# A change to a kernel

A Trainium2 kernel in raw Bass for eight cores. Each change is traced through the code before it is run; then its result is given, and at the end why.

## The inputs

From the reference program:

~~~python
kernel_name = 'mk_decoder_postln_d2_seqx_r8_5637a0'
~~~

The reference program's inputs, by name, type and shape, before any split over the cores:

~~~text
x: float32 [32, 64, 128]
ctx_1024: float32 [32, 64, 128]
mask_BxS2_bf1: bool [32, 64]
L0_attn_Wq: float32 [128, 128]
L0_attn_bq: float32 [128]
L0_attn_Wk: float32 [128, 128]
L0_attn_bk: float32 [128]
L0_attn_Wv: float32 [128, 128]
L0_attn_bv: float32 [128]
L0_xattn_Wq: float32 [128, 128]
L0_xattn_bq: float32 [128]
L0_xattn_Wk: float32 [128, 128]
L0_xattn_bk: float32 [128]
L0_xattn_Wv: float32 [128, 128]
L0_xattn_bv: float32 [128]
L0_xattn_Wo: float32 [128, 128]
L0_xattn_bo: float32 [128]
L0_ffn_Wq: float32 [128, 128]
L0_ffn_bq: float32 [128]
L0_ffn_Wk: float32 [128, 128]
L0_ffn_bk: float32 [128]
L0_ffn_Wv: float32 [128, 128]
L0_ffn_bv: float32 [128]
L0_ffn_Wo: float32 [128, 128]
L0_ffn_bo: float32 [128]
L0_ffn_Wg: float32 [128, 8]
L0_ffn_bg: float32 [8]
L0_ffn_W1: float32 [8, 128, 512]
L0_ffn_b1: float32 [8, 512]
L0_ffn_W2: float32 [8, 512, 128]
L0_ffn_b2: float32 [8, 128]
L1_attn_w_qkv: float32 [128, 384]
L1_attn_b_qkv: float32 [384]
L1_attn_w_out: float32 [128, 128]
L1_attn_b_out: float32 [128]
L1_xattn_Wq: float32 [128, 128]
L1_xattn_bq: float32 [128]
L1_xattn_Wk: float32 [128, 128]
L1_xattn_bk: float32 [128]
L1_xattn_Wv: float32 [128, 128]
L1_xattn_bv: float32 [128]
L1_xattn_Wo: float32 [128, 128]
L1_xattn_bo: float32 [128]
L1_xattn_g0: float32 [128]
L1_xattn_b0: float32 [128]
L1_xattn_g1: float32 [128]
L1_xattn_b1: float32 [128]
L1_ffn_router_w: float32 [8, 128]
L1_ffn_w_gate: float32 [8, 256, 128]
L1_ffn_w_up: float32 [8, 256, 128]
L1_ffn_w_down: float32 [8, 128, 256]
~~~

## The kernel

This version passes the check below. Parts that the changes do not touch are left out, as marked.

~~~python
from contextlib import ExitStack
import concourse.bass as bass
from concourse import mybir
F32 = mybir.dt.float32
F16 = mybir.dt.float16
BF16 = mybir.dt.bfloat16
U8 = mybir.dt.uint8
ALU = mybir.AluOpType
ACT = mybir.ActivationFunctionType
AX = mybir.AxisListType.X
P = 128
D = 128
SEQ = 64
BATCH = 32
CORES = 8
CORE_SEQS = BATCH // CORES
TOKENS = CORE_SEQS * SEQ
TILES = TOKENS // P
PAIR = P // SEQ
HEADS = 16
HD = D // HEADS
GROUPS = 4
GH = HEADS // GROUPS
HALF = HEADS // 2 * SEQ
VW = HD + 1
E = 8
D0 = 512 // P
F1 = 256 // P
INNER = (D0, F1)
BANK = 512
RING = 4
HIDDEN = 6
Y_RING = (2, 4)
BIASES, BIASED = 8, 3
LAG = 4
EPS = 1e-5
MHA_SCALE = float(HD) ** -0.5
ONE_SCALE = float(D) ** -0.5
ROPE_SCALE = 0.125
MASKED = -1e8
ATT = [["0q", "0k", "0v", "row 0v"],
# ... lines 42 to 45 left out
def att_width(name):
    return E if "gate" in name else D
W_OF = {}
W_PARTS = [0]
for part in ATT:
    at = W_PARTS[-1]
# ... lines 52 to 55 left out
W_ATT = W_PARTS[-1]
# ... lines 57 to 61 left out
W_MIX = W_DN1 + E * F1 * D
LOAD, PART = 2048, 512
COLS = ["0q", "0k", "0q partner", "0k partner", "m0k", "m2k", "m0q", "m1q", "m2q", "1q", "1k", "m1k", "m0v", "m1v"]
C_OF = {name: n for n, name in enumerate(COLS)}
C_B1 = len(COLS)
N_COLS = C_B1 + E * D0
K_ID, K_ROPE, K_BLOCK, K_GROUP = 0, P, P + SEQ, P + SEQ + GH
K_SIGN = K_GROUP + GROUPS
K_IOTA = K_SIGN + 1
K_ROPE_Q = K_IOTA + E
N_CONST = K_ROPE_Q + SEQ
H_X, H_CONST = 0, TOKENS
H_COLS = H_CONST + N_CONST
N_HEAD = H_COLS + N_COLS
CLOCK = {"start": (5, 0), "x0T": (1, 1), "v0": (2, 2), "o0": (1, 1), "v2ctx": (3, 3), "xT": (1, 1), "q": (1, 1), "m0.o": (0, 2),
         "m1.o": (0, 2), "m2.o": (0, 6), "oT": (1, 1), "m0.w": (1, 5), "m1.w": (1, 5), "v1": (4, 1), "o1": (1, 1), "w1": (1, 1),
         "zT": (1, 1), "m2.w": (0, 4), "x6T": (1, 1), "y": (3, 3), "s": (4, 0), "att0": (0, 0), "m2.y": (5, 0), "lb": (6, 0)}
class Signal:
    def __init__(self, sem, steps, inc=1):
        self.sem, self.steps, self.inc, self.given = sem, list(steps), inc, 0
        self.value = {x: (n + 1) * inc for n, x in enumerate(self.steps)}
        assert len(self.value) == len(self.steps)
    def after(self, step):
        return self.sem, self.value[step]
    def done(self, step):
        assert self.steps[self.given] == step, (self.steps[self.given], step)
        self.given += 1
        return self.sem, self.inc
def tensor_steps():
    first = ["x0T", "qk0", "v0", "ctxT", "s0", "kctx", "pT0", "o0", "v2ctx"]
    heads = {m: [f"m{m}.xT", f"m{m}.q", f"m{m}.s0", f"m{m}.s1", f"m{m}.pT0", f"m{m}.pT1", f"m{m}.o", f"m{m}.oT", f"m{m}.w"]
             for m in range(3)}
    heads[1].insert(2, "m1.kv")
    heads[2].insert(2, "m2.qt")
    second = ["x2T", "qk1", "v1", "s1", "pT1", "o1", "w1", "zT", "g0", "gT", "gb"]
    return first + heads[0] + second + heads[1] + heads[2] + ["x6T", "g1"]
def q_by_scalar(m, i):
    return m == 1 or i == 1
def by_head(i, hb):
    return i == 0 and hb == 0
def pt1_by_scalar(m, i):
    return m == 2 or i == 0
def scalar_steps(i):
    first = ["x0T", "ctxT", "p0", "k2", "pT0"]
    heads = {m: [f"m{m}.xT"] + [f"m{m}.q"] * q_by_scalar(m, i) + [f"m{m}.p0"] + [f"m{m}.p1", f"m{m}.pt0"] + [f"m{m}.pt1"] * pt1_by_scalar(m, i)
             + [f"m{m}.oT"] for m in range(3)}
    norm = {n: [f"{n}.ln", f"{n}.rstd"] for n in ("l0", "l1", "l2", "l3")}
    second = ["x2T", "q1", "p1", "pT1", "o1", "zT", "z16", "g0", "gT"]
    return (first + norm["l0"] + heads[0] + norm["l1"] + second + norm["l2"] + heads[1] + norm["l3"] + heads[2]
            + ["gelu", "x16", "x6T"])
def vector_steps(i):
    def norm(n, pool=False, affine=False):
        return [f"{n}.stats", f"{n}.var"] + [f"{n}.ve"] * pool + [f"{n}.a"] * affine + [n]
    first = ["q0", "k0", "v0", "nm0", "k0ctx", "vctx", "rec0", "y0"]
    heads = {m: [f"m{m}.q"] * (not q_by_scalar(m, i)) + ["m1.kbd", "m1.v"] * (m == 1) + ["m2.qt"] * (m == 2)
             + [f"m{m}.mx0"] + [f"m{m}.sc0"] * (not by_head(i, 0)) + [f"m{m}.mx1", f"m{m}.sc1"] + [f"m{m}.pt1"] * (not pt1_by_scalar(m, i))
             + [f"m{m}.den", f"m{m}.o"] + ["m2.oq"] * (m == 2) for m in range(3)}
    second = ["k1", "v1", "xb", "nm1", "rec1", "z", "z16", "gnm", "grec", "gates0", "yx", "yb"]
    return (first + norm("l0") + ["v2ctx"] + heads[0] + norm("l1") + second + norm("l2") + heads[1] + norm("l3")
            + heads[2] + norm("la", True, True) + ["m2.shift", "m2.y"] + norm("lb", True, True) + norm("l4", True)
            + ["x16"] + norm("l5", True))
def pool_steps():
    return ["k0", "k2", "la", "lb", "l4", "l5"]
def build(nc, t):
    ctx = ExitStack()
    with ctx:
        def sb(name, shape, dt=F32):
            return ctx.enter_context(nc.sbuf_tensor(name, shape, dt))
        def sem(name):
            return ctx.enter_context(nc.semaphore(name))
# ... lines 132 to 141 left out
        qcol = sb("qcol", [P, 3])
# ... lines 143 to 151 left out
        xT = sb("xT", [P, TILES, P])
        ctxT = sb("ctxT", [P, TILES, P])
        k0T = sb("k0T", [P, TILES, P])
        k2T = sb("k2T", [P, TILES, P])
        qT = sb("qT", [P, TILES, P])
        qz = sb("qz", [P, TILES, GROUPS, P])
        kT = sb("kT", [P, TILES, P])
        kbd = [sb(f"kbd{m}", [P, TILES, GH, P]) for m in range(3)]
        vpad = [sb(f"vpad{m}", [P, TILES, PAIR, HEADS // 2, 2, VW]) for m in range(3)]
        v1 = sb("v1", [SEQ, TILES, PAIR, D])
        probs = sb("probs", [P, TILES, 2, HALF])
        pt = sb("pt", [P, TILES, 2, HALF])
        p1 = sb("p1", [P, TILES, SEQ])
        p1T = sb("p1T", [SEQ, TILES, P])
        oT = sb("oT", [P, TILES, P])
        os_ = sb("os", [P, TILES, HEADS, HD])
        qt = sb("qt", [P, TILES, D])
        mx = sb("mx", [P, TILES, 2, HEADS // 2])
# ... lines 170 to 183 left out
        banks = {x: [ctx.enter_context(nc.psum_tensor(f"bank_{x}{i}", [P, BANK], F32)) for i in range(TILES)] for x in "abcx"}
# ... lines 185 to 190 left out
        wmix_hi_in = [sem(f"wmix_hi_in{n}") for n in loads]
        filled, rotated, masked, idle_filled = sem("filled"), sem("rotated"), sem("masked"), sem("idle_filled")
        wmix_lo = Signal(sem("wmix_lo"), parts)
        pe_did = [Signal(sem(f"tensor_did{i}"), tensor_steps()) for i in range(TILES)]
        act_did = [Signal(sem(f"scalar_did{i}"), scalar_steps(i)) for i in range(TILES)]
        dve_did = [Signal(sem(f"vector_did{i}"), vector_steps(i)) for i in range(TILES)]
        pool_did = [Signal(sem(f"pool_did{i}"), pool_steps()) for i in range(TILES)]
# ... lines 198 to 214 left out
        def h32_after(c):
            return (h32_by_vector if c in h32_by_vector.value else h32_by_scalar).after(c)
        def lo_after(c):
            return (lo_by_v if c in lo_by_v.value else lo_by_pool).after(c)
        def used_after(c):
            f, n = c
            return h_used.after(c) if c in h_used.value else y_full.after((f, n // INNER[f]))
        def lockstep(chain):
            live = [chain(i) for i in range(TILES)]
            while live:
                live = [c for c in live if next(c, "ended") != "ended"]
        xs = head[:, H_X:H_X + TOKENS].rearrange("p (t d) -> p t d", t=TILES)
        kc = head[:, H_CONST:H_CONST + N_CONST]
        cols = head[:, H_COLS:H_COLS + N_COLS]
        def weight(name):
            return watt[:, W_OF[name]:W_OF[name] + att_width(name)]
        def parity(ap, u):
            return ap.rearrange("p (j u i) -> p u j i", u=2, i=HD)[:, u]
        def row(name):
            return weight("row " + name)
        def col(name):
            return cols[:, C_OF[name]:C_OF[name] + 1]
        def at_bank(x, i, a=0, n=P):
            return banks[x][i][:, a:a + n]
        def scores(i, hb):
            return banks["ab"[hb]][i][:].rearrange("p (h k) -> p h k", k=SEQ)
        def attended(i):
            return at_bank("b", i, 0, HEADS * VW).rearrange("p (h w) -> p h w", h=HEADS)
        def up_bank(n):
            return banks["ab"[n % 2]][n % RING // 2]
        def y_bank(f, e):
            n = e % Y_RING[f]
            return banks["x"][n][:, 0:TOKENS] if n < 2 else banks["c"][n - 2][:, TOKENS:2 * TOKENS]
        def by_seq(ap):
            return ap.rearrange("p (s k) -> p s k", s=PAIR)
        def blocks(ap):
            return ap.unsqueeze(1).broadcast_to([P, GH, P])
        block_mask = kc[:, K_BLOCK:K_BLOCK + GH].unsqueeze(2).broadcast_to([P, GH, P])
        group_mask = kc[:, K_GROUP:K_GROUP + GROUPS].unsqueeze(2).broadcast_to([P, GROUPS, P])
        @block.sync
        def _(sp):
            sp.dma_start(head[:], t["head"]).then_inc(head_in, 16)
            sp.dma_start(cs[:].rearrange("p t d -> p (t d)"), t["ctx"]).then_inc(ctx_in, 16)
            at = slice(W_PARTS[1], W_PARTS[2])
            sp.dma_start(watt[:, at], t["watt"][:, at]).then_inc(watt_in[1], 16)
            sp.dma_start(b2[:], t["b2"]).then_inc(b2_in, 16)
            for n in loads:
                if n == W_GA1 // LOAD:
                    sp.wait_ge(wmix_hi_in[loads[W_GA1 // LOAD - 1]], 16)
                sp.dma_start(wmix32[:, n * LOAD:(n + 1) * LOAD], t["wmix"][:, n * LOAD:(n + 1) * LOAD]).then_inc(wmix32_in[n], 16)
            for i in range(TILES):
                sp.wait_ge(*dve_did[i].after("l5"))
                sp.dma_start(t["out"][i * P:(i + 1) * P], xs[:, i]).then_inc(stored, 16)
            sp.wait_ge(stored, 16 * TILES)
        @block.tensor
        def _(pe):
            mm = nc.tensor.matmul
            def transpose(out, src, n=P):
                return nc.tensor.transpose(out, src, kc[0:n, K_ID:K_ID + n])
            def prod3(out, left, right, first=True, last=True, check=False):
                mm(out, left(0), right(0), start=first, stop=False, skip_group_check=check)
                mm(out, left(0), right(1), start=False, stop=False, skip_group_check=check)
                return mm(out, left(1), right(0), start=False, stop=last, skip_group_check=check)
            def keep_clock(step, i, x="a"):
                for _ in range(CLOCK[step][i]):
                    mm(banks[x][i][:], idle[:, 0:P], idle[:], start=True, stop=True)
            def project(out, name, src):
                return mm(out, weight(name), src, start=True, stop=True)
            def with_bias(out, name):
                mm(out, first_row[:], row(name), start=True, stop=False)
            def project_tokens(out, src, name):
                return mm(out, src, weight(name), start=True, stop=True)
            def values_of(out, name, src):
                for b in range(PAIR):
                    for u in range(2):
                        last = mm(out[64 * u:64 * u + 64, b * 64:(b + 1) * 64], src[:, b * SEQ:(b + 1) * SEQ], parity(weight(name), u),
                                  start=True, stop=True)
                return last
            def single(i, a):
# ... lines 294 to 335 left out
                if a == 0:
                    pe.wait_ge(*act_did[i].after("k2"))
                    values_of(at_bank("c", i, 2 * P), "m2v", k2T[:, i]).then_inc(*pe_did[i].done("v2ctx"))
                    keep_clock("v2ctx", i)
                else:
                    pe.wait_ge(*act_did[i].after("o1"))
                    project_tokens(at_bank("c", i), oT[:, i], "1o").then_inc(*pe_did[i].done("w1"))
                    keep_clock("w1", i)
                yield
            def mha(i, m, normed):
                pe.wait_ge(*dve_did[i].after(normed))
                transpose(at_bank("x", i), xs[:, i]).then_inc(*pe_did[i].done(f"m{m}.xT"))
                keep_clock("xT", i)
                yield
                pe.wait_ge(*act_did[i].after(f"m{m}.xT"))
                project(at_bank("x", i, P), f"m{m}q", xT[:, i]).then_inc(*pe_did[i].done(f"m{m}.q"))
                if m == 1:
                    project(at_bank("c", i), "m1k", xT[:, i])
                    values_of(at_bank("c", i, P), "m1v", xT[:, i]).then_inc(*pe_did[i].done("m1.kv"))
                if m == 2:
                    mm(at_bank("c", i), xT[:, i], weight("m2q"), start=True, stop=True).then_inc(*pe_did[i].done("m2.qt"))
                keep_clock("q", i)
                if m == 0:
                    pe.wait_ge(masked, 4)
                    pe.wait_ge(*dve_did[i].after("vctx"))
# ... lines 361 to 363 left out
                            mm(banks["ab"[hb]][i][at, :], first_row16[:], amask[:, i, at].unsqueeze(1).broadcast_to([P, HEADS // 2, SEQ]),
                               start=True, stop=False, skip_group_check=True)
                yield
                pe.wait_ge(*(act_did if q_by_scalar(m, i) else dve_did)[i].after(f"m{m}.q"))
                pe.wait_ge(*(dve_did[i].after("m1.kbd") if m == 1 else pool_did[i].after(f"k{m}")))
                for g in range(GROUPS):
                    for b in range(PAIR):
                        at = slice(b * SEQ, (b + 1) * SEQ)
                        out = at_bank("ab"[g // 2], i, g % 2 * 256, 256)[at]
                        last = mm(out, qz[:, i, g, at], kbd[m][:, i, :, at], start=m > 0, stop=m > 0 or g % 2 == 1, skip_group_check=m == 0)
                    if g % 2:
                        last.then_inc(*pe_did[i].done(f"m{m}.s{g // 2}"))
                yield
                def transposed(hb):
                    pe.wait_ge(*act_did[i].after(f"m{m}.p{hb}"))
                    for j in range(4):
                        last = transpose(at_bank("ca"[hb], i, j * P), probs[:, i, hb, j * P:(j + 1) * P])
                    last.then_inc(*pe_did[i].done(f"m{m}.pT{hb}"))
                def attend(hb):
                    pe.wait_ge(*(dve_did if hb and not pt1_by_scalar(m, i) else act_did)[i].after(f"m{m}.pt{hb}"))
                    for j in range(4):
                        for b in range(PAIR):
                            last = mm(at_bank("b", i, (4 * hb + j) * 2 * VW, 2 * VW)[64 * b:64 * b + 64], pt[:, i, hb, j * P + b * SEQ:j * P + (b + 1) * SEQ],
                                      vpad[m][:, i, b, 4 * hb + j].rearrange("p u w -> p (u w)"), start=True, stop=True)
                    if hb == 1:
                        last.then_inc(*pe_did[i].done(f"m{m}.o"))
                        keep_clock(f"m{m}.o", i)
                transposed(0)
                if i == 0:
                    keep_clock("s", i, "x")
                    for j in range(TILES):
                        with_bias(at_bank("x", j, 2 * P), f"m{m}o")
                        if m < 2:
                            mm(at_bank("x", j, 2 * P), xT[:, j], kc[:, K_ID:K_ID + P], start=False, stop=False)
                else:
                    yield
                transposed(1)
                yield
                attend(0)
                keep_clock("att0", i, "c")
                if i == 0:
                    yield
                attend(1)
                yield
                pe.wait_ge(*dve_did[i].after("la" if m == 2 else f"m{m}.o"))
                transpose(at_bank("c", i), zs[:, i] if m == 2 else os_[:, i].rearrange("p h d -> p (h d)")).then_inc(*pe_did[i].done(f"m{m}.oT"))
                keep_clock("oT", i)
                if m < 2:
                    yield
                pe.wait_ge(*act_did[i].after(f"m{m}.oT"))
                mm(at_bank("x", i, 2 * P), oT[:, i], weight(f"m{m}o"), start=False, stop=True).then_inc(*pe_did[i].done(f"m{m}.w"))
                keep_clock(f"m{m}.w", i)
                yield
# ... lines 417 to 442 left out
            def gate_biases(i):
                pe.wait_ge(*dve_did[i].after("gates0"))
                transpose(at_bank("c", i, 3 * P)[0:E], gates[:, 0, i]).then_inc(*pe_did[i].done("gT"))
                yield
            def add_gate_biases(i):
                pe.wait_ge(*act_did[i].after("gT"))
                pe.wait_ge(b2_in, 16)
                mm(at_bank("c", i), gatesT[:, i], b2[:], start=True, stop=True).then_inc(*pe_did[i].done("gb"))
                yield
            def before_mixture1(i):
                pe.wait_ge(watt_in[3], 16)
                yield from mha(i, 1, "l2")
                yield from mha(i, 2, "l3")
                if i == 0:
                    for step in ("m2.y", "lb"):
                        pe.wait_ge(*dve_did[i].after(step))
                        keep_clock(step, i)
                pe.wait_ge(*dve_did[i].after("l4"))
                transpose(at_bank("x", i), xs[:, i]).then_inc(*pe_did[i].done("x6T"))
                keep_clock("x6T", i)
                yield
            def gate_scores(i):
                pe.wait_ge(*act_did[i].after("x6T"))
                mm(at_bank("c", i, P, E), xT[:, i], weight("gate 1"), start=True, stop=True).then_inc(*pe_did[i].done("g1"))
                yield
# ... lines 468 to 515 left out
        def _(act):
            go = nc.scalar.activation
            def copied(i, step, dst, src):
                act.wait_ge(*pe_did[i].after(step))
                go(dst, src, ACT.Copy).then_inc(*act_did[i].done(step))
            def norm(i, name):
                act.wait_ge(*dve_did[i].after(f"{name}.var"))
                go(ve[:, i], mv[:, i, 1:2], ACT.Ln, bias=eps[:]).then_inc(*act_did[i].done(f"{name}.ln"))
                act.wait_ge(*act_did[i].after(f"{name}.ln"))
                go(rstd[:, i], ve[:, i], ACT.Exp, scale=-0.5).then_inc(*act_did[i].done(f"{name}.rstd"))
                yield
            def softmax(i, a):
                act.wait_ge(*dve_did[i].after(f"nm{a}"))
                go(p1[:, i], at_bank("x", i, 3 * P, SEQ), ACT.Exp, bias=sm[:, i, 1:2],
                   accum_out=sm[:, i, 2:3]).then_inc(*act_did[i].done(f"p{a}"))
                yield
                if a == 0:
                    act.wait_ge(*pe_did[i].after("kctx"))
                    go(k2T[:, i], at_bank("c", i, P), ACT.Identity, bias=col("m2k")).then_inc(*act_did[i].done("k2"))
                copied(i, f"pT{a}", p1T[:, i], at_bank("a", i, 2 * P)[0:SEQ])
                yield
            def mha(i, m):
                copied(i, f"m{m}.xT", xT[:, i], at_bank("x", i))
                yield
                if q_by_scalar(m, i):
                    act.wait_ge(*pe_did[i].after(f"m{m}.q"))
                    act.wait_ge(rotated, 3)
                    for g in range(GROUPS):
                        at = slice(32 * g, 32 * g + 32)
                        last = go(qz[at, i, g], at_bank("x", i, P)[at], ACT.Identity, bias=qcol[at, m:m + 1], scale=MHA_SCALE)
                    last.then_inc(*act_did[i].done(f"m{m}.q"))
                yield
                def exp(hb):
                    if by_head(i, hb):
                        act.wait_ge(*dve_did[i].after(f"m{m}.mx{hb}"))
                        for h in range(HEADS // 2):
                            last = go(probs[:, i, hb, h * SEQ:(h + 1) * SEQ], scores(i, hb)[:, h], ACT.Exp, bias=mx[:, i, hb, h:h + 1])
                    else:
                        act.wait_ge(*dve_did[i].after(f"m{m}.sc{hb}"))
                        last = go(probs[:, i, hb], probs[:, i, hb], ACT.Exp)
                    last.then_inc(*act_did[i].done(f"m{m}.p{hb}"))
                exp(0)
                exp(1)
                if i:
                    yield
                act.wait_ge(*pe_did[i].after(f"m{m}.pT0"))
                go(pt[:, i, 0], banks["c"][i][:], ACT.Copy).then_inc(*act_did[i].done(f"m{m}.pt0"))
                yield
                if pt1_by_scalar(m, i):
                    act.wait_ge(*pe_did[i].after(f"m{m}.pT1"))
                    go(pt[:, i, 1], banks["a"][i][:], ACT.Copy).then_inc(*act_did[i].done(f"m{m}.pt1"))
                    if m == 2 and i == TILES - 1:
                        nc.scalar.preload_act_table_set("gelu_and_others")
                    yield
                if m == 2 and i == 0:
                    yield
                if m < 2:
                    act.wait_ge(*pe_did[i].after(f"m{m}.oT"))
                    go(oT[:, i], at_bank("c", i), ACT.Identity, bias=col(f"m{m}v")).then_inc(*act_did[i].done(f"m{m}.oT"))
                    yield
                else:
                    copied(i, f"m{m}.oT", oT[:, i], at_bank("c", i))
# ... lines 578 to 602 left out
            def gate_biases(i):
                copied(i, "gT", gatesT[:, i], at_bank("c", i, 3 * P)[0:E])
                yield
# ... lines 606 to 652 left out
            def weights(n):
                at = slice(W_PARTS[n], W_PARTS[n + 1])
                act.dma_start(watt[:, at], t["watt"][:, at]).then_inc(watt_in[n], 16)
# ... lines 656 to 666 left out
        def _(dve):
            v = nc.vector
            tt, stt = v.tensor_tensor, v.scalar_tensor_tensor
            def norm_stats(i, name, src):
                v.bn_stats(stats[:, i], src).then_inc(*dve_did[i].done(f"{name}.stats"))
                dve.wait_ge(*dve_did[i].after(f"{name}.stats"))
                v.bn_aggr(mv[:, i], stats[:, i]).then_inc(*dve_did[i].done(f"{name}.var"))
            def norm(i, name, src, pool=False, gain=None, shift=None, dst=None):
                dst = xs[:, i] if dst is None else dst
                norm_stats(i, name, src)
                if pool:
                    dve.wait_ge(*dve_did[i].after(f"{name}.var"))
                    v.tensor_scalar(ve[:, i], mv[:, i, 1:2], EPS, None, ALU.add).then_inc(*dve_did[i].done(f"{name}.ve"))
                if gain is not None:
                    dve.wait_ge(*dve_did[i].after(f"{name}.var"))
                    stt(zs[:, i], src, mv[:, i, 0:1], gain, ALU.subtract, ALU.mult).then_inc(*dve_did[i].done(f"{name}.a"))
                yield
                dve.wait_ge(*(pool_did[i].after(name) if pool else act_did[i].after(f"{name}.rstd")))
                if gain is None:
                    last = v.tensor_scalar(dst, src, mv[:, i, 0:1], rstd[:, i], ALU.subtract, ALU.mult)
                else:
                    dve.wait_ge(*dve_did[i].after(f"{name}.a"))
                    last = stt(dst, zs[:, i], rstd[:, i], shift, ALU.mult, ALU.add)
                last.then_inc(*dve_did[i].done(name))
                yield
            def place_values(i, m, src, step):
                for u in range(2):
                    at = slice(64 * u, 64 * u + 64)
                    last = v.tensor_copy(vpad[m][at, i, :, :, u, 0:HD], src[at].rearrange("p (b j d) -> p b j d", b=PAIR, d=HD))
                last.then_inc(*dve_did[i].done(step))
# ... lines 697 to 721 left out
            def mask():
                seqs = (lambda ap: ap.rearrange("p t (s k) -> p (t s) k", s=PAIR))
                dve.wait_ge(mask_in, 16)
                v.tensor_copy(kmask[:].rearrange("p t k -> p (t k)"), kmask8[:]).then_inc(masked, 1)
                dve.wait_ge(masked, 1)
                v.reduce_max(seq_any[:], seqs(kmask[:]), AX).then_inc(masked, 1)
                dve.wait_ge(masked, 2)
                tt(seqs(ctx_low[:]), seqs(kmask[:]), seq_any[:].unsqueeze(2).broadcast_to([P, TILES * PAIR, SEQ]), ALU.subtract).then_inc(masked, 1)
                dve.wait_ge(masked, 3)
                v.tensor_scalar(amask[:], ctx_low[:], -MASKED, None, ALU.mult).then_inc(masked, 1)
            def context(i):
                dve.wait_ge(masked, 4)
                dve.wait_ge(*pe_did[i].after("kctx"))
                stt(k0T[:, i], at_bank("b", i, P), col("m0k"), kmask[:, i], ALU.add, ALU.mult).then_inc(*dve_did[i].done("k0ctx"))
                dve.wait_ge(filled, 3)
                place_values(i, 0, at_bank("b", i, 2 * P), "vctx")
                yield
            def mha(i, m):
                if not q_by_scalar(m, i):
                    dve.wait_ge(*pe_did[i].after(f"m{m}.q"))
                    stt(qz[:, i], blocks(at_bank("x", i, P)), col(f"m{m}q"), group_mask, ALU.add, ALU.mult).then_inc(*dve_did[i].done(f"m{m}.q"))
                if m == 1:
                    dve.wait_ge(*pe_did[i].after("m1.kv"))
                    stt(kbd[1][:, i], blocks(at_bank("c", i)), col("m1k"), block_mask, ALU.add, ALU.mult).then_inc(*dve_did[i].done("m1.kbd"))
                    place_values(i, 1, at_bank("c", i, P), "m1.v")
                if m == 2:
                    dve.wait_ge(*pe_did[i].after("m2.qt"))
                    dve.wait_ge(rotated, 4)
                    tt(qt[:, i], at_bank("c", i), row("m2q"), ALU.add).then_inc(*dve_did[i].done("m2.qt"))
                yield
                for hb in range(2):
                    dve.wait_ge(*pe_did[i].after(f"m{m}.s{hb}"))
                    v.reduce_max(mx[:, i, hb], scores(i, hb), AX, negate=True).then_inc(*dve_did[i].done(f"m{m}.mx{hb}"))
                    if by_head(i, hb):
                        continue
                    dve.wait_ge(*dve_did[i].after(f"m{m}.mx{hb}"))
                    tt(probs[:, i, hb].rearrange("p (h k) -> p h k", k=SEQ), scores(i, hb),
                       mx[:, i, hb].unsqueeze(2).broadcast_to([P, HEADS // 2, SEQ]), ALU.add).then_inc(*dve_did[i].done(f"m{m}.sc{hb}"))
                yield
                if not pt1_by_scalar(m, i):
                    dve.wait_ge(*pe_did[i].after(f"m{m}.pT1"))
                    v.tensor_copy(pt[:, i, 1], banks["a"][i][:]).then_inc(*dve_did[i].done(f"m{m}.pt1"))
                if i or m < 2:
                    yield
                dve.wait_ge(*pe_did[i].after(f"m{m}.o"))
                v.reciprocal(rden[:, i], attended(i)[:, :, HD]).then_inc(*dve_did[i].done(f"m{m}.den"))
                dve.wait_ge(*dve_did[i].after(f"m{m}.den"))
                tt(os_[:, i], attended(i)[:, :, 0:HD], rden[:, i].unsqueeze(2).broadcast_to([P, HEADS, HD]), ALU.mult).then_inc(*dve_did[i].done(f"m{m}.o"))
                yield
            def residual(i, m, name):
                dve.wait_ge(*pe_did[i].after(f"m{m}.w"))
                yield from norm(i, name, at_bank("x", i, 2 * P))
            def before_mixture0(i):
                yield from single(i, 0)
                dve.wait_ge(*pe_did[i].after("o0"))
                stt(at_bank("x", i, 2 * P), at_bank("x", i), sm[:, i, 3:4], xs[:, i], ALU.mult, ALU.add).then_inc(*dve_did[i].done("y0"))
                dve.wait_ge(*dve_did[i].after("y0"))
                yield from norm(i, "l0", at_bank("x", i, 2 * P))
# ... lines 780 to 795 left out
            def gates0(i):
                dve.wait_ge(*act_did[i].after("g0"))
                v.reciprocal(sm[:, i, 3:4], sm[:, i, 2:3]).then_inc(*dve_did[i].done("grec"))
                dve.wait_ge(*dve_did[i].after("grec"))
                v.tensor_scalar(gates[:, 0, i], ge[:, i], sm[:, i, 3:4], None, ALU.mult).then_inc(*dve_did[i].done("gates0"))
                yield
            def residuals(i):
                tt(ys[:, i], zs[:, i], xs[:, i], ALU.add).then_inc(*dve_did[i].done("yx"))
                yield
            def add_biases(i):
                dve.wait_ge(*pe_did[i].after("gb"))
                dve.wait_ge(*y_read.after((0, BIASED - 1)))
                tt(ys[:, i], ys[:, i], at_bank("c", i), ALU.add).then_inc(*dve_did[i].done("yb"))
                yield
# ... lines 810 to 852 left out
                def spread(ap):
                    return ap.unsqueeze(2).broadcast_to([P, TILES, E])
                def first_of(vals, top, c, onehot, n):
                    tt(onehot, vals, spread(top), ALU.is_equal).then_inc(*gate_link.done(n))
                    dve.wait_ge(*gate_link.after(n))
                    stt(tmp, onehot, -float(E), iota, ALU.mult, ALU.add).then_inc(*gate_link.done(n + 1))
                    dve.wait_ge(*gate_link.after(n + 1))
                    yield
                    v.tensor_reduce(c, tmp, AX, ALU.min).then_inc(*gate_link.done(n + 2))
                    dve.wait_ge(*gate_link.after(n + 2))
                    tt(onehot, tmp, spread(c), ALU.is_equal).then_inc(*gate_link.done(n + 3))
                    dve.wait_ge(*gate_link.after(n + 3))
                    yield
# ... lines 866 to 954 left out
            def leave(i):
                dve.wait_ge(*y_read.after((1, E - 1)))
                yield from norm(i, "l5", ys[:, i], pool=True)
# ... lines 958 to 975 left out
        def _(pool):
            g = nc.gpsimd
            def split(n):
                at = slice(n * PART, (n + 1) * PART)
                pool.wait_ge(wmix32_in[n * PART // LOAD], 16)
                pool.wait_ge(wmix_hi_in[n * PART // LOAD], 16)
                g.tensor_tensor(wmix[:, 1, at], wmix32[:, at], wmix[:, 0, at], ALU.subtract).then_inc(*wmix_lo.done(n))
            def key_blocks(i, m):
                pool.wait_ge(*(act_did[i].after("k2") if m else dve_did[i].after("k0ctx")))
                g.tensor_tensor(kbd[m][:, i], blocks((k2T if m else k0T)[:, i]), block_mask, ALU.mult).then_inc(*pool_did[i].done(f"k{m}"))
            def power(i, name):
                pool.wait_ge(*dve_did[i].after(f"{name}.ve"))
                g.tensor_tensor(rstd[:, i], ve[:, i], half[:], ALU.pow).then_inc(*pool_did[i].done(name))
            def lo(f, n):
                c = (f, n)
                pool.wait_ge(*hi_done.after(c))
                pool.wait_ge(*h32_after(c))
                g.tensor_tensor(h16[:, n % HIDDEN, 1], h32[:, n % HIDDEN], h16[:, n % HIDDEN, 0], ALU.subtract).then_inc(*lo_by_pool.done(c))
            def load_hi(n):
                pool.dma_start(wmix[:, 0, n * LOAD:(n + 1) * LOAD], t["wmix"][:, n * LOAD:(n + 1) * LOAD]).then_inc(wmix_hi_in[n], 16)
            for m in range(3):
                g.memset(vpad[m][:].rearrange("p t b j u w -> p (t b j u w)"), 0.0)
            g.memset(qz[:].rearrange("p t g k -> p (t g k)"), 0.0)
            g.memset(eps[:], EPS)
            g.memset(half[:], -0.5)
            g.memset(first_row[:], 0.0)
# ... lines 1002 to 1040 left out
def _arrays(inputs):
# ... lines 1042 to 1046 left out
    bias = {"0q": f["L0_attn_bq"], "0k": f["L0_attn_bk"], "0v": f["L0_attn_bv"],
            "m1q": bqkv[0:D], "m1k": bqkv[D:2 * D], "m1v": bqkv[2 * D:], "m1o": f["L1_attn_b_out"]}
# ... lines 1049 to 1053 left out
        bias[x] = f[f"L1_xattn_{x}"]
# ... lines 1055 to 1058 left out
    def att(name):
        return np.broadcast_to(bias[name[4:]][None], (P, att_width(name))) if name.startswith("row ") else proj[name]
# ... lines 1061 to 1069 left out
    consts = np.zeros((P, N_CONST), np.float32)
# ... lines 1071 to 1076 left out
    consts[:, K_ROPE:K_ROPE + SEQ] = table.T
    consts[:, K_ROPE_Q:K_ROPE_Q + SEQ] = table.T * np.float32(ROPE_SCALE)
    consts[p, K_BLOCK + p // HD % GH] = 1
    consts[p, K_GROUP + p // (HD * GH)] = MHA_SCALE
    consts[:, K_SIGN] = np.where(p % 2 == 0, -1, 1)
    consts[:, K_IOTA:K_IOTA + E] = np.arange(E)
    mask = f["mask_BxS2_bf1"].view(np.uint8)
    shared = {"watt": watt, "wmix": wmix, "b2": f["L0_ffn_b2"]}
    def by_tile(a):
        return a.reshape(TILES, P, D).transpose(1, 0, 2).reshape(P, TOKENS)
# ... lines 1087 to 1092 left out
def kernel(**inputs):
    import numpy as np
    import concourse.bacc as bacc
    from concourse.bass_utils import run_bass_kernel_spmd
    nc = bacc.Bacc("TRN2", target_bir_lowering=False, num_devices=CORES)
    cores = [{"in_" + name: np.ascontiguousarray(a) for name, a in core.items()} for core in _arrays(inputs)]
    t = {name[3:]: nc.dram_tensor(name, a.shape, mybir.dt.from_np(a.dtype), kind="ExternalInput").ap() for name, a in cores[0].items()}
    t["out"] = nc.dram_tensor("out", (TOKENS, D), F32, kind="ExternalOutput").ap()
    build(nc, t)
    r = run_bass_kernel_spmd(nc, cores, core_ids=list(range(CORES)))
    return np.concatenate([core["out"].reshape(CORE_SEQS, SEQ, D) for core in r.results], axis=0)
~~~

## The check

Each version is built for the chip and then run in the instruction-level simulator with its race detector on. The run must end, and the outputs must be finite and agree with the reference within bounds. A version can fail by a data race, a semaphore race, a deadlock, NaN or inf, wrong values, a read of memory that it has not written, or a refusal by the build. The simulator fills memory that was never written with NaN and refuses most reads of bytes that still belong to an earlier tile.

## Change 1, to the kernel above

~~~diff
--- before.py
+++ after.py
@@ -65,17 +65,17 @@
 C_OF = {name: n for n, name in enumerate(COLS)}
 C_B1 = len(COLS)
 N_COLS = C_B1 + E * D0
-K_ID, K_ROPE, K_BLOCK, K_GROUP = 0, P, P + SEQ, P + SEQ + GH
-K_SIGN = K_GROUP + GROUPS
+K_ID, K_ROPE, K_BLOCK = 0, P, P + SEQ
+K_SIGN = K_BLOCK + GH
 K_IOTA = K_SIGN + 1
 K_ROPE_Q = K_IOTA + E
 N_CONST = K_ROPE_Q + SEQ
 H_X, H_CONST = 0, TOKENS
 H_COLS = H_CONST + N_CONST
 N_HEAD = H_COLS + N_COLS
-CLOCK = {"start": (5, 0), "x0T": (1, 1), "v0": (2, 2), "o0": (1, 1), "v2ctx": (3, 3), "xT": (1, 1), "q": (1, 1), "m0.o": (0, 2),
-         "m1.o": (0, 2), "m2.o": (0, 6), "oT": (1, 1), "m0.w": (1, 5), "m1.w": (1, 5), "v1": (4, 1), "o1": (1, 1), "w1": (1, 1),
-         "zT": (1, 1), "m2.w": (0, 4), "x6T": (1, 1), "y": (3, 3), "s": (4, 0), "att0": (0, 0), "m2.y": (5, 0), "lb": (6, 0)}
+CLOCK = {"start": (5, 0), "x0T": (1, 1), "v0": (2, 2), "o0": (1, 1), "v2ctx": (3, 3), "xT": (1, 1), "m0.o": (0, 0),
+         "m1.o": (0, 0), "m2.o": (0, 6), "oT": (2, 0), "m0.w": (1, 5), "m1.w": (1, 5), "v1": (4, 1), "o1": (1, 1), "w1": (1, 1),
+         "zT": (1, 1), "m2.w": (0, 4), "x6T": (1, 1), "y": (3, 3), "s": (0, 4), "m2.y": (5, 0), "lb": (6, 0)}
 class Signal:
     def __init__(self, sem, steps, inc=1):
         self.sem, self.steps, self.inc, self.given = sem, list(steps), inc, 0
@@ -87,24 +87,20 @@
         assert self.steps[self.given] == step, (self.steps[self.given], step)
         self.given += 1
         return self.sem, self.inc
-def tensor_steps():
+def in_quarters(i, hb):
+    return i == 1 and hb == 1
+def by_head(i, hb):
+    return i == 0 and hb == 0
+def tensor_steps(i):
     first = ["x0T", "qk0", "v0", "ctxT", "s0", "kctx", "pT0", "o0", "v2ctx"]
-    heads = {m: [f"m{m}.xT", f"m{m}.q", f"m{m}.s0", f"m{m}.s1", f"m{m}.pT0", f"m{m}.pT1", f"m{m}.o", f"m{m}.oT", f"m{m}.w"]
-             for m in range(3)}
-    heads[1].insert(2, "m1.kv")
-    heads[2].insert(2, "m2.qt")
+    heads = {m: [f"m{m}.xT", f"m{m}.q"] + ["m1.k", "m1.v"] * (m == 1) + ["m2.qt"] * (m == 2) + [f"m{m}.sA", f"m{m}.s", f"m{m}.pT0"]
+             + [f"m{m}.pT1a"] * in_quarters(i, 1) + [f"m{m}.pT1", f"m{m}.o", f"m{m}.oT", f"m{m}.w"] for m in range(3)}
     second = ["x2T", "qk1", "v1", "s1", "pT1", "o1", "w1", "zT", "g0", "gT", "gb"]
     return first + heads[0] + second + heads[1] + heads[2] + ["x6T", "g1"]
-def q_by_scalar(m, i):
-    return m == 1 or i == 1
-def by_head(i, hb):
-    return i == 0 and hb == 0
-def pt1_by_scalar(m, i):
-    return m == 2 or i == 0
 def scalar_steps(i):
     first = ["x0T", "ctxT", "p0", "k2", "pT0"]
-    heads = {m: [f"m{m}.xT"] + [f"m{m}.q"] * q_by_scalar(m, i) + [f"m{m}.p0"] + [f"m{m}.p1", f"m{m}.pt0"] + [f"m{m}.pt1"] * pt1_by_scalar(m, i)
-             + [f"m{m}.oT"] for m in range(3)}
+    heads = {m: [f"m{m}.xT", f"m{m}.q"] + ["m1.v"] * (m == 1) + [f"m{m}.p0"] + [f"m{m}.p1a"] * in_quarters(i, 1) + [f"m{m}.p1", f"m{m}.pt0"]
+             + [f"m{m}.pt1b"] * in_quarters(i, 1) + [f"m{m}.oT"] for m in range(3)}
     norm = {n: [f"{n}.ln", f"{n}.rstd"] for n in ("l0", "l1", "l2", "l3")}
     second = ["x2T", "q1", "p1", "pT1", "o1", "zT", "z16", "g0", "gT"]
     return (first + norm["l0"] + heads[0] + norm["l1"] + second + norm["l2"] + heads[1] + norm["l3"] + heads[2]
@@ -113,8 +109,8 @@
     def norm(n, pool=False, affine=False):
         return [f"{n}.stats", f"{n}.var"] + [f"{n}.ve"] * pool + [f"{n}.a"] * affine + [n]
     first = ["q0", "k0", "v0", "nm0", "k0ctx", "vctx", "rec0", "y0"]
-    heads = {m: [f"m{m}.q"] * (not q_by_scalar(m, i)) + ["m1.kbd", "m1.v"] * (m == 1) + ["m2.qt"] * (m == 2)
-             + [f"m{m}.mx0"] + [f"m{m}.sc0"] * (not by_head(i, 0)) + [f"m{m}.mx1", f"m{m}.sc1"] + [f"m{m}.pt1"] * (not pt1_by_scalar(m, i))
+    heads = {m: ["m1.kbd"] * (m == 1) + ["m2.qt"] * (m == 2) + [f"m{m}.mx0"] + [f"m{m}.sc0"] * (not by_head(i, 0)) + [f"m{m}.mx1"]
+             + ([f"m{m}.sc1a", f"m{m}.sc1", f"m{m}.pt1a"] if in_quarters(i, 1) else [f"m{m}.sc1", f"m{m}.pt1"])
              + [f"m{m}.den", f"m{m}.o"] + ["m2.oq"] * (m == 2) for m in range(3)}
     second = ["k1", "v1", "xb", "nm1", "rec1", "z", "z16", "gnm", "grec", "gates0", "yx", "yb"]
     return (first + norm("l0") + ["v2ctx"] + heads[0] + norm("l1") + second + norm("l2") + heads[1] + norm("l3")
@@ -154,7 +150,6 @@
         k0T = sb("k0T", [P, TILES, P])
         k2T = sb("k2T", [P, TILES, P])
         qT = sb("qT", [P, TILES, P])
-        qz = sb("qz", [P, TILES, GROUPS, P])
         kT = sb("kT", [P, TILES, P])
         kbd = [sb(f"kbd{m}", [P, TILES, GH, P]) for m in range(3)]
         vpad = [sb(f"vpad{m}", [P, TILES, PAIR, HEADS // 2, 2, VW]) for m in range(3)]
@@ -191,7 +186,7 @@
         wmix_hi_in = [sem(f"wmix_hi_in{n}") for n in loads]
         filled, rotated, masked, idle_filled = sem("filled"), sem("rotated"), sem("masked"), sem("idle_filled")
         wmix_lo = Signal(sem("wmix_lo"), parts)
-        pe_did = [Signal(sem(f"tensor_did{i}"), tensor_steps()) for i in range(TILES)]
+        pe_did = [Signal(sem(f"tensor_did{i}"), tensor_steps(i)) for i in range(TILES)]
         act_did = [Signal(sem(f"scalar_did{i}"), scalar_steps(i)) for i in range(TILES)]
         dve_did = [Signal(sem(f"vector_did{i}"), vector_steps(i)) for i in range(TILES)]
         pool_did = [Signal(sem(f"pool_did{i}"), pool_steps()) for i in range(TILES)]
@@ -250,7 +245,6 @@
         def blocks(ap):
             return ap.unsqueeze(1).broadcast_to([P, GH, P])
         block_mask = kc[:, K_BLOCK:K_BLOCK + GH].unsqueeze(2).broadcast_to([P, GH, P])
-        group_mask = kc[:, K_GROUP:K_GROUP + GROUPS].unsqueeze(2).broadcast_to([P, GROUPS, P])
         @block.sync
         def _(sp):
             sp.dma_start(head[:], t["head"]).then_inc(head_in, 16)
@@ -350,11 +344,9 @@
                 pe.wait_ge(*act_did[i].after(f"m{m}.xT"))
                 project(at_bank("x", i, P), f"m{m}q", xT[:, i]).then_inc(*pe_did[i].done(f"m{m}.q"))
                 if m == 1:
-                    project(at_bank("c", i), "m1k", xT[:, i])
-                    values_of(at_bank("c", i, P), "m1v", xT[:, i]).then_inc(*pe_did[i].done("m1.kv"))
+                    project(at_bank("c", i), "m1k", xT[:, i]).then_inc(*pe_did[i].done("m1.k"))
                 if m == 2:
                     mm(at_bank("c", i), xT[:, i], weight("m2q"), start=True, stop=True).then_inc(*pe_did[i].done("m2.qt"))
-                keep_clock("q", i)
                 if m == 0:
                     pe.wait_ge(masked, 4)
                     pe.wait_ge(*dve_did[i].after("vctx"))
@@ -364,24 +356,46 @@
                             mm(banks["ab"[hb]][i][at, :], first_row16[:], amask[:, i, at].unsqueeze(1).broadcast_to([P, HEADS // 2, SEQ]),
                                start=True, stop=False, skip_group_check=True)
                 yield
-                pe.wait_ge(*(act_did if q_by_scalar(m, i) else dve_did)[i].after(f"m{m}.q"))
+                def score(groups, step):
+                    for g in groups:
+                        rows = slice(32 * g, 32 * g + 32)
+                        for b in range(PAIR):
+                            at = slice(b * SEQ, (b + 1) * SEQ)
+                            last = mm(at_bank("ab"[g // 2], i, g % 2 * 256, 256)[at], qT[rows, i, at], kbd[m][rows, i, :, at],
+                                      start=m > 0, stop=m > 0 or g % 2 == 1, skip_group_check=m == 0)
+                    last.then_inc(*pe_did[i].done(f"m{m}.{step}"))
+                if m == 1:
+                    values_of(at_bank("c", i, P), "m1v", xT[:, i]).then_inc(*pe_did[i].done("m1.v"))
+                if i:
+                    yield
+                pe.wait_ge(*act_did[i].after(f"m{m}.q"))
                 pe.wait_ge(*(dve_did[i].after("m1.kbd") if m == 1 else pool_did[i].after(f"k{m}")))
-                for g in range(GROUPS):
-                    for b in range(PAIR):
-                        at = slice(b * SEQ, (b + 1) * SEQ)
-                        out = at_bank("ab"[g // 2], i, g % 2 * 256, 256)[at]
-                        last = mm(out, qz[:, i, g, at], kbd[m][:, i, :, at], start=m > 0, stop=m > 0 or g % 2 == 1, skip_group_check=m == 0)
-                    if g % 2:
-                        last.then_inc(*pe_did[i].done(f"m{m}.s{g // 2}"))
+                score((0, 2), "sA")
+                if i == 0:
+                    yield
+                pe.wait_ge(*pe_did[i].after(f"m{m}.sA"))
+                score((1, 3), "s")
+                if i:
+                    keep_clock("s", i, "x")
                 yield
                 def transposed(hb):
-                    pe.wait_ge(*act_did[i].after(f"m{m}.p{hb}"))
+                    pe.wait_ge(*act_did[i].after(f"m{m}.p{hb}a" if in_quarters(i, hb) else f"m{m}.p{hb}"))
                     for j in range(4):
-                        last = transpose(at_bank("ca"[hb], i, j * P), probs[:, i, hb, j * P:(j + 1) * P])
+                        if in_quarters(i, hb) and j == 2:
+                            pe.wait_ge(*act_did[i].after(f"m{m}.p1"))
+                        last = transpose(at_bank("c", 0, j * P) if in_quarters(i, hb) and j > 1 else at_bank("ca"[hb], i, j * P),
+                                         probs[:, i, hb, j * P:(j + 1) * P])
+                        if in_quarters(i, hb) and j == 1:
+                            last.then_inc(*pe_did[i].done(f"m{m}.pT1a"))
                     last.then_inc(*pe_did[i].done(f"m{m}.pT{hb}"))
                 def attend(hb):
-                    pe.wait_ge(*(dve_did if hb and not pt1_by_scalar(m, i) else act_did)[i].after(f"m{m}.pt{hb}"))
+                    if hb == 0:
+                        pe.wait_ge(*act_did[i].after(f"m{m}.pt0"))
+                    else:
+                        pe.wait_ge(*dve_did[i].after(f"m{m}.pt1a" if in_quarters(i, hb) else f"m{m}.pt1"))
                     for j in range(4):
+                        if in_quarters(i, hb) and j == 2:
+                            pe.wait_ge(*act_did[i].after(f"m{m}.pt1b"))
                         for b in range(PAIR):
                             last = mm(at_bank("b", i, (4 * hb + j) * 2 * VW, 2 * VW)[64 * b:64 * b + 64], pt[:, i, hb, j * P + b * SEQ:j * P + (b + 1) * SEQ],
                                       vpad[m][:, i, b, 4 * hb + j].rearrange("p u w -> p (u w)"), start=True, stop=True)
@@ -389,20 +403,16 @@
                         last.then_inc(*pe_did[i].done(f"m{m}.o"))
                         keep_clock(f"m{m}.o", i)
                 transposed(0)
+                transposed(1)
                 if i == 0:
-                    keep_clock("s", i, "x")
                     for j in range(TILES):
                         with_bias(at_bank("x", j, 2 * P), f"m{m}o")
                         if m < 2:
                             mm(at_bank("x", j, 2 * P), xT[:, j], kc[:, K_ID:K_ID + P], start=False, stop=False)
-                else:
-                    yield
-                transposed(1)
-                yield
-                attend(0)
-                keep_clock("att0", i, "c")
-                if i == 0:
-                    yield
+                    attend(0)
+                yield
+                if i:
+                    attend(0)
                 attend(1)
                 yield
                 pe.wait_ge(*dve_did[i].after("la" if m == 2 else f"m{m}.o"))
@@ -537,36 +547,42 @@
             def mha(i, m):
                 copied(i, f"m{m}.xT", xT[:, i], at_bank("x", i))
                 yield
-                if q_by_scalar(m, i):
-                    act.wait_ge(*pe_did[i].after(f"m{m}.q"))
-                    act.wait_ge(rotated, 3)
-                    for g in range(GROUPS):
-                        at = slice(32 * g, 32 * g + 32)
-                        last = go(qz[at, i, g], at_bank("x", i, P)[at], ACT.Identity, bias=qcol[at, m:m + 1], scale=MHA_SCALE)
-                    last.then_inc(*act_did[i].done(f"m{m}.q"))
-                yield
+                act.wait_ge(*pe_did[i].after(f"m{m}.q"))
+                act.wait_ge(rotated, 3)
+                go(qT[:, i], at_bank("x", i, P), ACT.Identity, bias=qcol[:, m:m + 1], scale=MHA_SCALE).then_inc(*act_did[i].done(f"m{m}.q"))
+                yield
+                if m == 1:
+                    act.wait_ge(*pe_did[i].after("m1.v"))
+                    act.wait_ge(*dve_did[i].after("m1.kbd"))
+                    for u in range(2):
+                        at = slice(64 * u, 64 * u + 64)
+                        last = go(vpad[1][at, i, :, :, u, 0:HD], at_bank("c", i, P)[at].rearrange("p (b j d) -> p b j d", b=PAIR, d=HD), ACT.Copy)
+                    last.then_inc(*act_did[i].done("m1.v"))
+                    yield
                 def exp(hb):
                     if by_head(i, hb):
                         act.wait_ge(*dve_did[i].after(f"m{m}.mx{hb}"))
                         for h in range(HEADS // 2):
                             last = go(probs[:, i, hb, h * SEQ:(h + 1) * SEQ], scores(i, hb)[:, h], ACT.Exp, bias=mx[:, i, hb, h:h + 1])
+                    elif in_quarters(i, hb):
+                        act.wait_ge(*dve_did[i].after(f"m{m}.sc{hb}a"))
+                        go(probs[:, i, hb, 0:256], probs[:, i, hb, 0:256], ACT.Exp).then_inc(*act_did[i].done(f"m{m}.p{hb}a"))
+                        act.wait_ge(*dve_did[i].after(f"m{m}.sc{hb}"))
+                        last = go(probs[:, i, hb, 256:512], probs[:, i, hb, 256:512], ACT.Exp)
                     else:
                         act.wait_ge(*dve_did[i].after(f"m{m}.sc{hb}"))
                         last = go(probs[:, i, hb], probs[:, i, hb], ACT.Exp)
                     last.then_inc(*act_did[i].done(f"m{m}.p{hb}"))
                 exp(0)
                 exp(1)
-                if i:
-                    yield
                 act.wait_ge(*pe_did[i].after(f"m{m}.pT0"))
                 go(pt[:, i, 0], banks["c"][i][:], ACT.Copy).then_inc(*act_did[i].done(f"m{m}.pt0"))
-                yield
-                if pt1_by_scalar(m, i):
+                if in_quarters(i, 1):
                     act.wait_ge(*pe_did[i].after(f"m{m}.pT1"))
-                    go(pt[:, i, 1], banks["a"][i][:], ACT.Copy).then_inc(*act_did[i].done(f"m{m}.pt1"))
-                    if m == 2 and i == TILES - 1:
-                        nc.scalar.preload_act_table_set("gelu_and_others")
-                    yield
+                    go(pt[:, i, 1, 256:512], banks["c"][0][:, 256:512], ACT.Copy).then_inc(*act_did[i].done(f"m{m}.pt1b"))
+                if m == 2 and i == TILES - 1:
+                    nc.scalar.preload_act_table_set("gelu_and_others")
+                yield
                 if m == 2 and i == 0:
                     yield
                 if m < 2:
@@ -737,32 +753,37 @@
                 place_values(i, 0, at_bank("b", i, 2 * P), "vctx")
                 yield
             def mha(i, m):
-                if not q_by_scalar(m, i):
-                    dve.wait_ge(*pe_did[i].after(f"m{m}.q"))
-                    stt(qz[:, i], blocks(at_bank("x", i, P)), col(f"m{m}q"), group_mask, ALU.add, ALU.mult).then_inc(*dve_did[i].done(f"m{m}.q"))
                 if m == 1:
-                    dve.wait_ge(*pe_did[i].after("m1.kv"))
+                    dve.wait_ge(*pe_did[i].after("m1.k"))
                     stt(kbd[1][:, i], blocks(at_bank("c", i)), col("m1k"), block_mask, ALU.add, ALU.mult).then_inc(*dve_did[i].done("m1.kbd"))
-                    place_values(i, 1, at_bank("c", i, P), "m1.v")
                 if m == 2:
                     dve.wait_ge(*pe_did[i].after("m2.qt"))
                     dve.wait_ge(rotated, 4)
                     tt(qt[:, i], at_bank("c", i), row("m2q"), ALU.add).then_inc(*dve_did[i].done("m2.qt"))
                 yield
+                def shifted(hb, h0, h1):
+                    at = slice(h0, h1)
+                    return tt(probs[:, i, hb].rearrange("p (h k) -> p h k", k=SEQ)[:, at], scores(i, hb)[:, at],
+                              mx[:, i, hb, at].unsqueeze(2).broadcast_to([P, h1 - h0, SEQ]), ALU.add)
+                dve.wait_ge(*pe_did[i].after(f"m{m}.s"))
                 for hb in range(2):
-                    dve.wait_ge(*pe_did[i].after(f"m{m}.s{hb}"))
                     v.reduce_max(mx[:, i, hb], scores(i, hb), AX, negate=True).then_inc(*dve_did[i].done(f"m{m}.mx{hb}"))
                     if by_head(i, hb):
                         continue
                     dve.wait_ge(*dve_did[i].after(f"m{m}.mx{hb}"))
-                    tt(probs[:, i, hb].rearrange("p (h k) -> p h k", k=SEQ), scores(i, hb),
-                       mx[:, i, hb].unsqueeze(2).broadcast_to([P, HEADS // 2, SEQ]), ALU.add).then_inc(*dve_did[i].done(f"m{m}.sc{hb}"))
-                yield
-                if not pt1_by_scalar(m, i):
+                    if in_quarters(i, hb):
+                        shifted(hb, 0, 4).then_inc(*dve_did[i].done(f"m{m}.sc{hb}a"))
+                        shifted(hb, 4, 8).then_inc(*dve_did[i].done(f"m{m}.sc{hb}"))
+                    else:
+                        shifted(hb, 0, 8).then_inc(*dve_did[i].done(f"m{m}.sc{hb}"))
+                yield
+                if in_quarters(i, 1):
+                    dve.wait_ge(*pe_did[i].after(f"m{m}.pT1a"))
+                    v.tensor_copy(pt[:, i, 1, 0:256], at_bank("a", i, 0, 256)).then_inc(*dve_did[i].done(f"m{m}.pt1a"))
+                else:
                     dve.wait_ge(*pe_did[i].after(f"m{m}.pT1"))
                     v.tensor_copy(pt[:, i, 1], banks["a"][i][:]).then_inc(*dve_did[i].done(f"m{m}.pt1"))
-                if i or m < 2:
-                    yield
+                yield
                 dve.wait_ge(*pe_did[i].after(f"m{m}.o"))
                 v.reciprocal(rden[:, i], attended(i)[:, :, HD]).then_inc(*dve_did[i].done(f"m{m}.den"))
                 dve.wait_ge(*dve_did[i].after(f"m{m}.den"))
@@ -995,7 +1016,6 @@
                 pool.dma_start(wmix[:, 0, n * LOAD:(n + 1) * LOAD], t["wmix"][:, n * LOAD:(n + 1) * LOAD]).then_inc(wmix_hi_in[n], 16)
             for m in range(3):
                 g.memset(vpad[m][:].rearrange("p t b j u w -> p (t b j u w)"), 0.0)
-            g.memset(qz[:].rearrange("p t g k -> p (t g k)"), 0.0)
             g.memset(eps[:], EPS)
             g.memset(half[:], -0.5)
             g.memset(first_row[:], 0.0)
@@ -1077,7 +1097,6 @@
     consts[:, K_ROPE:K_ROPE + SEQ] = table.T
     consts[:, K_ROPE_Q:K_ROPE_Q + SEQ] = table.T * np.float32(ROPE_SCALE)
     consts[p, K_BLOCK + p // HD % GH] = 1
-    consts[p, K_GROUP + p // (HD * GH)] = MHA_SCALE
     consts[:, K_SIGN] = np.where(p % 2 == 0, -1, 1)
     consts[:, K_IOTA:K_IOTA + E] = np.arange(E)
     mask = f["mask_BxS2_bf1"].view(np.uint8)
~~~

### Trace

1. Hunks in order.
 - Constants: `K_GROUP` goes and `K_SIGN = K_BLOCK + GH`. `CLOCK` loses "q" and "att0" and changes the counts for "s", "oT", "m0.o" and "m1.o".
 - Step lists: `tensor_steps(i)` gains `m1.k`, `m1.v`, `sA`, `s` and `pT1a`. The scalar list gains `m1.v`, `p1a` and `pt1b`. The vector list gains `sc1a` and `pt1a`, and loses `m.q` and `m1.v`.
 - `qz`, its memset and `group_mask` are removed.
 - PE `mha`: `m1.k` is signalled alone, `values_of` moves behind a yield, and scores use 32-row slices of `qT` and `kbd`. Transposes and attends are reordered, and tile 1 borrows bank c0.
 - ACT `mha`: writes `qT` and `vpad[1]`, and for tile 1 does `exp(1)` in two halves and copies one half of `pt1` (`pt1b`).
 - DVE `mha`: `kbd` only, a single wait on `s`, halved shifts, halved `pt1`.
 - `_arrays`: the `K_GROUP` constant is removed.

2. Offsets. The removed table had 4 columns, and `K_SIGN` moves from P+SEQ+GH+4 to P+SEQ+GH. `K_IOTA`, `K_ROPE_Q`, `N_CONST` and `H_COLS` all derive from it, and `head` is indexed through these names. Lines 1071 to 1076 are left out. Closed on the printed lines.

3. Step order against code.
 - ACT for tile 1, m=1: xT, q, v, p0, p1a, p1, pt0, pt1b, oT. The code issues `m1.q`, then the `vpad` writes, `exp(0)`, the two halves of `exp(1)`, `pt0`, `pt1b`: equal.
 - DVE tile 0: mx0 (then `continue`), mx1, sc1, pt1, den, o. DVE tile 1: mx0, sc0, mx1, sc1a, sc1, pt1a, den, o. Both match.
 - PE tile 1: xT, q, k, v, sA, s, pT0, pT1a, pT1, o, oT, w. It matches, so the assertion in `done` holds.

4. Lockstep order on PE for m=1, naming tile and segment: 0A 1A (xT), 0B 1B (q and k), 0C (`values_of`, waits on q and kbd, sA), 1C (`values_of`), 0D (s), 1D (sA, s), 0E (transposes, bias, `attend(0)`), 1E (transposes), 0F (`attend(1)`), 1F (both attends), 0G (oT).

5. Do the row tiles collide? The output is `at_bank("ab"[g // 2], i, g % 2 * 256, 256)`. In sA, g=0 writes bank a columns 0-255 and g=2 writes bank b columns 0-255: different row tiles, different banks. For one g, b=0 and b=1 use one row tile and disjoint quadrants. g=1 and g=3 come back to banks a and b, but only after `pe.wait_ge(*pe_did[i].after(f"m{m}.sA"))`. The Trainium skill (TensorE) says matmuls complete in program order, so an increment on the last of sA covers all four. Closed by that wait. Start partitions 0, 32, 64 and 96 are row positions that page lists.

6. Values. `qT` holds scale·q + `qcol`. The old `qz` held the same numbers on the 32 rows of group g and zeros elsewhere, so contracting 32 rows gives the same sum. `qcol` already served all of m=0,1,2 for tile 1. For m=0 the mask matmul has `start=True` and the scores have `start=False`. For m>0, g=1 with start clears bits but not data, and g=0 is already finished. Values agree.

7. Is `qT` overwritten while still read? ACT writes it after PE `m{m}.q`. The earlier readers on PE (s0, s1, the previous `s`) precede that step in PE order, and matmuls complete in order. Closed by `act.wait_ge(*pe_did[i].after(f"m{m}.q"))`.

8. ACT writing `vpad[1]` needs the Pool memset finished. ACT waits on `dve_did[i].after("m1.kbd")`, and DVE passed `filled, 3` in `context` before it. The wait also keeps ACT's read of bank c apart from DVE's. PE reads `vpad[1]` after ACT `pt0`, a later step. Closed as to ACT.

9. Borrowed bank c0. Tile 1 transposes j=2,3 into c0 columns 256-511 in 1E. ACT reads c0 for tile 0's `pt0`, and 0E's `attend(0)` waits for that before 1E. The next PE write to c0 is oT in 0G. 1F waits `m{m}.pt1b` of tile 1 before it. DVE's `pt1a` read is in a1, while PE's later j=2,3 go to c0. Closed on both sides.

10. Bank x. The bias matmuls for j=0,1 run in 0E. Tile 1's q read of x1 was waited for in 1D, and tile 0's in 0C. The four idle matmuls into x1 come after that wait in 1D and before 0E. Closed.

11. Bank b and bank a after the scores. `attend` writes b only after `transposed(1)` has waited on `p1` (for tile 1, at j=2), which follows DVE's `sc1`. `transposed(1)` writes a after `p0`, hence after the last score read of a. Closed.

12. Bank c in m=1, PE against DVE. Before the change, `m1.kv` was raised by the last `values_of` matmul, so DVE touched bank c only when PE had finished with it. Now `project(at_bank("c", i), "m1k", ...)` raises `m1.k`, and DVE waits only on that before `stt(kbd[1][:, i], blocks(at_bank("c", i)), ...)`, reading c columns 0-127 on 128 partitions. PE later runs `values_of(at_bank("c", i, P), "m1v", xT[:, i])`, writing c columns 128-255 on partitions 0-63 and 64-127. Is there a wait on kbd before it?

13. Tile 0: 0B raises `m1.k`, then 1B waits ACT `m1.xT` of tile 1, then 0C opens with `values_of`. The wait on `m1.kbd` stands after it in 0C, before the scores. ACT's `m1.xT` of tile 1 follows PE's transpose and ACT's own queue; it does not depend on DVE's kbd of tile 0. No edge in either direction: DVE does not wait on `m1.v`, and PE does not wait on `m1.kbd`.

14. Tile 1: 0C waits on kbd of tile 0 only. 1C then writes c1 while DVE may be reading c1 for kbd of tile 1. The same gap. The bytes are disjoint, but the Trainium skill (PSUM) states that two engines on one bank and quadrant collide even at disjoint columns, for a TensorE write against a VectorE read among others. Four quadrants of c0 and c1 are touched by both. The pair is unordered in every run, and it overlaps closely: kbd is a 512-element PSUM read that starts on `m1.k`, and the value matmuls are issued after one short segment of the other tile.

15. Deadlock. ACT's `pt1b` of tile 1 needs 1E, which needs 0E, which needs `pt0` of tile 0, issued earlier on ACT. ACT's `m1.v` needs 0C or 1C, whose `values_of` has no wait of its own. No cycle found.

16. Weighing. Shapes, step lists, values and the borrowed bank hold. The fault is the unordered PE write and DVE read of bank c between `m1.k` and `m1.kbd`. It exists for both tiles on every schedule as a missing edge. It counts only if disjoint columns of one bank are treated as a conflict, as the check's PSUM bank rule suggests. The forecast is a race on that bank.

Verdict before the run: it fails with a data race (chance of passing: 27 in 100).

### Result

The version failed with a data race.

~~~text
PsumBankConflict: PSUM bank conflict (core 0): DVE READ(bank_c0) and the earlier PE WRITE(bank_c0) both use PSUM bank 4, partitions 0-31, and nothing orders them: the earlier instruction is PE instruction #509 and engine DVE is only synchronized with PE instructions through #504.
Prior Instruction I-828 :  PE Matmult out=[dt.float32@bank_c0_set+192:[[512, 64], [1, 64]]] in=[dt.float32@watt_set+2448:[[3992, 128], [16, 8], [1, 8]], dt.float32@xT_set+64:[[256, 128], [1, 64]]] start_tensor_calc=True stop_tensor_calc=True tile_size=(128, 64) tile_position=(0, 0) 
Current Instruction I-2070 : DVE TensorScalarPtr wait:S[tensor_did0]>=32 out=[dt.float32@kbd1_set:[[1024, 128], [1, 512]]] in=[dt.float32@bank_c0_set:[[512, 128], [0, 4], [1, 128]], dt.float32@head_set+536:[[571, 128], [1, 1]], dt.float32@head_set+448:[[571, 128], [1, 4], [0, 128]]] op0=AluOpType.add reverse0=False op1=AluOpType.mult reverse1=False apply_transpose=False is_tensor_scalar_addr=False is_scalar_tensor_tensor=True is_tensor_tensor_scan=False negate_second_output=False  update:S[vector_did0]++1
~~~

## Trying a fix

Steps 12 to 14 found this. PE #509 is `values_of` writing `bank_c0` from column 192, partitions 0-31; DVE I-2070 is the `kbd1` read, whose `tensor_did0` >= 32 is `m1.k` and covers PE only through #504. `values_of` must wait for `m1.kbd`, on both tiles.

~~~diff
--- before.py
+++ after.py
@@ -366,4 +366,5 @@
                     last.then_inc(*pe_did[i].done(f"m{m}.{step}"))
                 if m == 1:
+                    pe.wait_ge(*dve_did[i].after("m1.kbd"))
                     values_of(at_bank("c", i, P), "m1v", xT[:, i]).then_inc(*pe_did[i].done("m1.v"))
                 if i:
~~~

The wait puts every value matmul after the DVE read of bank c on the same tile. DVE needs only `m1.k`, raised one segment earlier, so no cycle arises, and no signal count or allocation changes. Later writers of bank c wait for ACT `p0`, which follows `m1.v`. The remaining risk is a hidden fault in the 32-row score matmuls or in the borrowed bank c0; both appear ordered. Chance of passing: 83 in 100.

The patched version deadlocked.

~~~text
DeadlockException: Deadlock detected!
simulate(): machine quiescent with 63 timeline(s) still parked — deadlock:
  core 0 I-1049: parked on DeviceAcquire { device: Engine { engine: PE, component: WAIT_STAGE }, role: OTHER, parts: DeviceParts { mask: 65535, mode: 0 } }
  core 0 I-1049: parked on SemWait { wait: SyncWait { sync_type: semaphore, id: 130, ant_name: Some("scalar_did0"), wait_mode: sem_ge_imm, wait_value: Some(41), wait_reg: None }, receive_overhead_ns: 29 }
  core 0 I-1051: parked on DeviceAcquire { device: Engine { engine: PE, component: WAIT_STAGE }, role: OTHER, parts: DeviceParts { mask: 65535, mode: 0 } }
  core 0 I-1053: parked on DeviceAcquire { device: Engine { engine: PE, component: WAIT_STAGE }, role: OTHER, parts: DeviceParts { mask: 65535, mode: 0 } }
[cut]
~~~

### A second try, on top of the first

The first patch's cause stands: no bank conflict is reported, and a hidden deadlock shows. The message is cut. Counting `scalar_steps(0)`, `scalar_did0` 41 is `m2.oT`, so PE is parked at tile 0's `m2.w`. It has passed tile 1's `pt1b`. The change gave both ACT chains one `yield` after their copies, where tile 1 had had one more than tile 0 before the printed `if m == 2 and i == 0: yield`. That line used to even them out; now it delays tile 0, so ACT meets tile 1's `m2.oT` copy first. That copy needs PE's tile 1 transpose, which stands behind the parked `m2.w`, because PE does not yield between `m2.oT` and `m2.w`. ACT has to copy tile 0 first. Removing the stale yield does that without touching PE's order.

~~~diff
--- before.py
+++ after.py
@@ -585,6 +585,4 @@
                     nc.scalar.preload_act_table_set("gelu_and_others")
                 yield
-                if m == 2 and i == 0:
-                    yield
                 if m < 2:
                     act.wait_ge(*pe_did[i].after(f"m{m}.oT"))
~~~

With equal yields ACT copies tile 0's `m2.oT` before tile 1's, matching PE's order, and `m2.w` of tile 0 can start. In the DVE chain both tiles also reach `den` in one segment, before PE needs `la`. Step lists stay as they are. The remaining risk is the left-out tail after `m2.oT`, which likely relied on the two chains being level, as they are again. Chance of passing: 80 in 100.

The patched version passed the check.

The pass confirms both edits together: the deadlock run had already shown the first to clear the bank report, and the second was not tested alone. The patched version was not run on a chip. Both faults are cured. PE's `values_of` gives up its overlap with DVE's `m1.kbd` read, which the bank rule requires; the separate `m1.k` signal stays. ACT's own wait for `m1.kbd` is now implied by `m1.v`. The second forecast's remark on the tail after `m2.oT` was a guess at left-out lines.

## Why change 1 failed

The rule that decides the race is in the message and agrees with the Trainium skill's PSUM page: accesses by two engines to one bank and quadrant must be ordered, even at disjoint columns. Formerly both products preceded one `m1.kv` increment, and DVE waited for that.

The deadlock follows another rule: where two chains share one in-order queue on each of two engines, both engines must meet the dependent steps of the two tiles in a compatible order. The `yield` counts in `lockstep` set that order, so taking yields out of one chain can turn it round.

A chip would be harmed if the two accesses to bank c overlap: that page reports errors and wrong read data (not run).

The trace in hindsight. The forecast was right. Steps 12 and 13 decided it: DVE waits only for `m1.k`, and PE's `m1.kbd` wait follows `values_of`. Step 14's same gap on tile 1 shows in the code but was not reported; the patched version closes it with the same wait. Step 16 credits the check with a PSUM bank rule that the printed check does not contain; the rule is the one step 14 takes from the skill page. Its doubt, whether disjoint columns count, is settled: they do. Step 15 looked for a deadlock and missed the one at `m2.oT`: step 4 laid out PE's segments for m=1 only, and ACT's segments for m=2, where the special `yield` stands, were not laid out. The race hid that deadlock in the first run. The borrowed bank c0 of step 9 stays in the patched version.

To carry over. When one completion signal over several matmuls is split so that a reader starts earlier, check whether the remaining matmuls write the same PSUM bank and quadrants, disjoint columns included, before a wait on that reader. When yields of interleaved chains change, lay out the order of every engine again, for each special case.
